# A change to a kernel

A Trainium2 kernel in raw Bass. Each change is traced through the code before it is run; then its result is given, and at the end why.

## The inputs

From the reference program:

~~~python
kernel_name = 'mk_flamingo_gated_d4_seqx_r8_2fc57e'
~~~

The reference program's inputs, by name, type and shape:

~~~text
x: float32 [4, 512, 128]
ctx_1024: float32 [4, 154, 128]
fside_Bx16xSxS2_0: float32 [4, 16, 512, 154]
mask_1x1xSxS2_ik0: int32 [1, 1, 512, 154]
g_xattn: float32 [4]
g_ffn: float32 [4]
L0_xattn_Wq: float32 [128, 128]
L0_xattn_Wk: float32 [128, 128]
L0_xattn_Wv: float32 [128, 128]
L0_xattn_Wo: float32 [128, 128]
L0_xattn_W1: float32 [512, 128]
L0_xattn_b1: float32 [512]
L0_xattn_W2: float32 [128, 512]
L0_xattn_b2: float32 [128]
L0_xattn_g1: float32 [128]
L0_xattn_be1: float32 [128]
L0_xattn_g2: float32 [128]
L0_xattn_be2: float32 [128]
L0_ffn_Wr: float32 [128, 8]
L0_ffn_W1: float32 [8, 128, 512]
L0_ffn_W3: float32 [8, 128, 512]
L0_ffn_W2: float32 [8, 512, 128]
L1_xattn_W_Q: float32 [128, 1024]
L1_xattn_W_K: float32 [128, 1024]
L1_xattn_W_V: float32 [128, 1024]
L1_xattn_W_O: float32 [1024, 128]
L1_ffn_router_w: float32 [16, 128]
L1_ffn_router_bias: float32 [16]
L1_ffn_up_proj: float32 [16, 128, 64]
L1_ffn_gate_proj: float32 [16, 128, 64]
L1_ffn_down_proj: float32 [16, 64, 128]
L1_ffn_sh_gate: float32 [128, 128]
L1_ffn_sh_up: float32 [128, 128]
L1_ffn_sh_down: float32 [128, 128]
L2_xattn_Wq: float32 [128, 128]
L2_xattn_bq: float32 [128]
L2_xattn_Wk: float32 [128, 128]
L2_xattn_bk: float32 [128]
L2_xattn_Wv: float32 [128, 128]
L2_xattn_bv: float32 [128]
L2_xattn_Wo: float32 [128, 128]
L2_xattn_bo: float32 [128]
L2_ffn_Wr: float32 [8, 128]
L2_ffn_W1: float32 [8, 128, 512]
L2_ffn_W2: float32 [8, 512, 128]
L3_xattn_Wk: float32 [128, 128]
L3_xattn_Wv: float32 [128, 128]
L3_xattn_bv: float32 [128]
L3_xattn_Wq: float32 [128, 128]
L3_xattn_bq: float32 [128]
L3_xattn_Wo: float32 [128, 128]
L3_xattn_bo: float32 [128]
L3_ffn_ln1_w: float32 [128]
L3_ffn_ln1_b: float32 [128]
L3_ffn_q_w: float32 [128, 128]
L3_ffn_q_b: float32 [128]
L3_ffn_k_w: float32 [128, 128]
L3_ffn_k_b: float32 [128]
L3_ffn_v_w: float32 [128, 128]
L3_ffn_v_b: float32 [128]
L3_ffn_o_w: float32 [128, 128]
L3_ffn_o_b: float32 [128]
L3_ffn_ln2_w: float32 [128]
L3_ffn_ln2_b: float32 [128]
L3_ffn_router_w: float32 [128, 16]
L3_ffn_fc1_w: float32 [16, 128, 512]
L3_ffn_fc1_b: float32 [16, 512]
L3_ffn_fc2_w: float32 [16, 512, 128]
L3_ffn_fc2_b: float32 [16, 128]
~~~

## The kernel

This version passes the check below. Parts that the changes do not touch are left out, as marked.

~~~python
from contextlib import ExitStack, contextmanager
import numpy as np
import concourse.bass as bass
from concourse import mybir
ALU = mybir.AluOpType
ACT = mybir.ActivationFunctionType
F32 = mybir.dt.float32
I32 = mybir.dt.int32
AX_X = mybir.AxisListType.X
P = 128
B, S, D = 4, 512, 128
NT = B * S // P
TB = S // P
S2 = 154
KM_, KR = 128, S2 - 128
H = 16
HG = 4
RR = HG * KR
# ... lines 19 to 21 left out
LOW = -3.0e38
# ... lines 23 to 30 left out
def constants():
# ... lines 32 to 52 left out
    at, cols = 0, []
# ... lines 54 to 58 left out
CONSTS = constants()
# ... lines 60 to 64 left out
class Tally:
# ... lines 66 to 71 left out
    def end(self):
        assert self.k == self.per, (self.k, self.per)
class Own:
    def __init__(self, eng, sem, base=0):
        self.eng, self.sem, self.base, self.i, self.per, self.k = eng, sem, base, 0, 0, 0
    def done(self, ins):
        ins.then_inc(self.sem, 1)
        self.k += 1
    def wait(self):
        self.eng.wait_ge(self.sem, self.i * self.per + (self.base + self.k))
    def loop(self, i, per):
        self.base, self.k, self.i, self.per = self.base + self.k, 0, i, per
    def end(self, count):
        assert self.k == self.per, (self.k, self.per)
        self.base, self.i, self.k, self.per = self.base + count * self.per, 0, 0, 0
# ... lines 87 to 103 left out
def ln_stats_vector(nc, dve, own, stats, tmp, src, var_ready, std_ready, tiles=range(NT)):
# ... lines 105 to 120 left out
def quad_attention(nc, m, c):
    nm, late = c["name"], c["late"]
    W, DK = 9, 8
    VF = H * W + 32 - W
# ... lines 125 to 127 left out
        tiles = [None] + [(b, b * TB + 3) for b in range(B)]
# ... lines 129 to 131 left out
        tiles = [(t // TB, t) for t in range(NT)]
# ... lines 133 to 137 left out
    slot, written = {}, {}
# ... lines 139 to 170 left out
    with ExitStack() as ctx:
        sb = lambda s, shape: ctx.enter_context(nc.sbuf_tensor(f"{nm}_{s}", shape, F32))
        ps = lambda s, shape: ctx.enter_context(nc.psum_tensor(f"{nm}_{s}", shape, F32))
# ... lines 174 to 179 left out
        V, Vr = sb("V", [P, B, VF]), sb("Vr", [RR, B, VF])
        mx, rin = sb("mx", [P, 2, H]), sb("rin", [P, H, 1])
# ... lines 182 to 189 left out
        psS, psT = ps("psS", [P, 4, 512]), ps("psT", [P, 2, 512])
# ... lines 191 to 197 left out
        t_full, t_done = sem("t_full"), sem("t_done")
# ... lines 199 to 206 left out
        def _(sp):
# ... lines 208 to 213 left out
            for b in range(B):
                for i in range(TB):
                    if b >= 1:
                        sp.wait_ge(t_full, slot[("z", (b - 1) * TB + i, 4)] + 1)
# ... lines 218 to 223 left out
        def _(pool):
# ... lines 225 to 234 left out
            for t in range(NTL):
# ... lines 236 to 238 left out
                if t >= 2:
                    pool.wait_ge(t_full, slot[("z", t - 2, 4)] + 1)
# ... lines 241 to 249 left out
        def _(pe):
# ... lines 251 to 255 left out
            def turn_x(n, part):
# ... lines 257 to 261 left out
                last.then_inc(t_full, 1)
            def queries(n, g):
                pe.wait_ge(t_done, slot[("x", n, 1 if late else 0)] + 1)
                bank = fill(("q", n, g))
                if g < HG:
                    pe.matmul(bank[:, 0:512], wq[:, g * P:(g + 1) * P], xnT[:, QW - 512:QW], start=True, stop=True).then_inc(t_full, 1)
# ... lines 268 to 271 left out
                last.then_inc(t_full, 1)
            def scores(t, u):
                n, k = block_of(t)
                if u == 0:
                    pe.wait_ge(t_done, slot[("q", n, HG if late else HG - 1)] + 1)
# ... lines 277 to 280 left out
                for g in (0, 1, 2) if u == 0 else (3,):
                    at = (g % 3) * S2
# ... lines 283 to 293 left out
            def turn_scores(t, g):
# ... lines 295 to 301 left out
                last.then_inc(t_full, 1)
            def values(t):
                pe.wait_ge(t_done, slot[("z", t, 4)] + 1)
# ... lines 305 to 308 left out
                for v, e in ((V, lambda h: E[:, t % 2, h]), (Vr, lambda h: Er[:, t % 2, h // HG])):
                    for g in range(HG):
                        for j in range(HG):
                            h = HG * g + j
                            for b, lo, hi in ([(tiles[t][0], 0, P)] if tiles[t] else [(b, 32 * b, 32 * b + 32) for b in range(B)]):
                                last = pe.matmul(psO[32 * j:32 * j + 32, g * P + lo:g * P + hi], v[:, b, h * W:h * W + 32], e(h)[:, lo:hi],
                                                 start=(v is V and g == 0 and lo == 0), stop=(v is Vr and g == HG - 1 and hi == P),
                                                 skip_group_check=True)
# ... lines 317 to 327 left out
            def project(t):
                for key in ("y", "y2") if tiles[t] is None else ("y",):
# ... lines 330 to 338 left out
                    for i, (o, x) in enumerate(parts):
                        last = pe.matmul(o, x, wo, start=(i == 0), stop=(not late and i == len(parts) - 1), skip_group_check=True)
                        if late:
                            last = pe.matmul(o, m.ones[0:1, :], m.row("L2_xattn_bo"), start=False, stop=(i == len(parts) - 1),
                                             skip_group_check=True)
# ... lines 344 to 346 left out
            for n in range(8):
# ... lines 348 to 350 left out
                pe.matmul(fill(("k", n))[:, 0:HK], wk[:, g * P:(g + 1) * P], ctx_all[:, half * HK:(half + 1) * HK],
                          start=True, stop=True).then_inc(t_full, 1)
# ... lines 353 to 356 left out
            for bank, rows, keys, done in ((fill(("v", 0)), P, lambda b: m.ctxT[:, b, 0:KM_], t_full),
                                           (psM[:], RR, lambda b: ctr[:, b].rearrange("p h k -> p (h k)"), vr_full)):
                for b in range(B):
                    o = bank[0:rows, b * P:(b + 1) * P]
                    last = pe.matmul(o, keys(b), wv, start=(b == 0), stop=(not late and b == B - 1), skip_group_check=True)
                    if late:
                        last = pe.matmul(o, m.ones[0:1, 0:rows], m.row("L2_xattn_bv"), start=False, stop=(b == B - 1),
                                         skip_group_check=True)
# ... lines 365 to 370 left out
            pe.wait_ge(t_done, slot[("k", 7)] + 1)
# ... lines 372 to 398 left out
        def _(act):
            def keep(key, dst, src, **kw):
                act.wait_ge(t_full, slot[key] + 1)
# ... lines 402 to 405 left out
            def keep_x(n, part):
                if n >= 1:
                    act.wait_ge(t_full, slot[("q", n - 1, HG - 1)] + 1)
# ... lines 409 to 414 left out
            def keep_queries(n, g):
# ... lines 416 to 424 left out
                else:
                    act.wait_ge(t_full, slot[("q", n, g)] + 1)
# ... lines 427 to 430 left out
            def exponentials(t, g):
# ... lines 432 to 434 left out
                act.wait_ge(t_full, slot[("z", t, g)] + 1)
# ... lines 436 to 486 left out
        def _(dve):
# ... lines 488 to 494 left out
            nc.vector.memset(V[:, :, H * W:VF], 0.0).then_inc(v_clear, 1)
# ... lines 496 to 516 left out
            def maxima(t, u):
                dve.wait_ge(s_full, 2 * t + u + 1)
                if u == 0:
                    if not late:
                        dve.wait_ge(bias_in[t % TB], 16 * (t // TB) + 16)
                    elif t >= NZ:
                        dve.wait_ge(t_full, slot[("z", t - NZ, 4)] + 1)
# ... lines 524 to 580 left out
def wide_attention(nc, m, c):
# ... lines 582 to 585 left out
    with ExitStack() as ctx:
        sb = lambda s, shape: ctx.enter_context(nc.sbuf_tensor(f"{nm}_{s}", shape, F32))
        ps = lambda s, shape: ctx.enter_context(nc.psum_tensor(f"{nm}_{s}", shape, F32))
# ... lines 589 to 591 left out
        G = sb("G", [P, B, H, S2])
        Z = sb("Z", [P, 2, H, S2])
        KT = Z[:].rearrange("p a h k -> p (a h k)").rearrange("p (j k) -> p j k", j=KB)
# ... lines 595 to 597 left out
        V = m.pair[:].rearrange("p a t d -> p (a t d)").rearrange("p (b f) -> p b f", b=B)
# ... lines 599 to 601 left out
        psS, psT, psO = ps("psS", [P, 2, 512]), ps("psT", [P, 2, 512]), ps("psO", [P, 2, 512])
# ... lines 603 to 610 left out
        t_full, t_free, o_full, o_free = sem("t_full"), sem("t_free"), sem("o_full"), sem("o_free")
# ... lines 612 to 632 left out
        def _(pool):
            for t in range(NT):
                pool.wait_ge(rin_done, t + 1)
                if t >= 2:
                    pool.wait_ge(t_full, 5 * (t - 2) + 5)
# ... lines 638 to 649 left out
        def _(pe):
# ... lines 651 to 675 left out
            for b in range(B):
                for g in range(G3):
# ... lines 678 to 682 left out
                    for j in js:
                        for a in range(2):
                            at = (j - js[0]) * S2
# ... lines 686 to 709 left out
            def turn_probs(t, k):
# ... lines 711 to 719 left out
                last.then_inc(t_full, 1)
# ... lines 721 to 767 left out
        def _(act):
# ... lines 769 to 774 left out
            for n in range(2 * B):
                act.wait_ge(v_in, n + 1)
                b, j = divmod(n, 2)
                nc.scalar.copy(V[0:KM, b, j * 512:(j + 1) * 512], kv_bank[n % 4][0:KM, :]).then_inc(v_out, 1)
# ... lines 779 to 816 left out
        def _(dve):
# ... lines 818 to 841 left out
            def reduce(t, g):
                if t >= 2:
# ... lines 844 to 846 left out
                    dve.wait_ge(t_full, 5 * (t - 2) + last_k + 1)
# ... lines 848 to 851 left out
                for h in range(hs.start, hs.stop):
                    at = (h - hs.start) * S2
# ... lines 854 to 861 left out
            def keep_probs(t, k):
# ... lines 863 to 866 left out
                dve.wait_ge(t_full, n + 1)
# ... lines 868 to 902 left out
def norm_transpose(nc, m, name, src, dst, w=None, b=None, turn=True):
    with ExitStack() as ctx:
        sb = lambda s, shape: ctx.enter_context(nc.sbuf_tensor(f"{name}_{s}", shape, F32))
        ps = lambda s, shape: ctx.enter_context(nc.psum_tensor(f"{name}_{s}", shape, F32))
# ... lines 907 to 910 left out
        x_ready, t_full, xt_ready = sem("x_ready"), sem("t_full"), sem("xt_ready")
# ... lines 912 to 916 left out
        def _(act):
            act.wait_ge(var_ready, 1)
            nc.scalar.activation(ln[:, 8], ln[:, 7], ACT.Sqrt).then_inc(std_ready, 1)
            for c in range(NT // TB if turn else 0):
                act.wait_ge(t_full, c + 1)
# ... lines 922 to 927 left out
        def _(pe):
            for t in range(NT if turn else 0):
                pe.wait_ge(x_ready, t + 1)
                last = pe.transpose(psT[:, t // TB, (t % TB) * P:(t % TB + 1) * P], dst[:, t], m.ident)
                if t % TB == TB - 1:
                    last.then_inc(t_full, 1)
# ... lines 934 to 940 left out
def mixture(nc, m, name, c):
# ... lines 942 to 946 left out
    with ExitStack() as ctx:
        sb = lambda s, shape: ctx.enter_context(nc.sbuf_tensor(f"{name}_{s}", shape, F32))
        ps = lambda s, shape: ctx.enter_context(nc.psum_tensor(f"{name}_{s}", shape, F32))
# ... lines 950 to 958 left out
        own_v, std_ready, x_ready, t_full, t_done = (sem(s) for s in ("own_v", "std_ready", "x_ready", "t_full", "t_done"))
# ... lines 960 to 987 left out
        def _(pe):
            def turn(k):
# ... lines 990 to 994 left out
                last.then_inc(t_full, 1)
# ... lines 996 to 1008 left out
            def logits():
                pe.wait_ge(t_done, TB)
                for t in range(NT):
                    last = pe.matmul(psL[:, t * E:(t + 1) * E], m.XT[:, t * P:(t + 1) * P], c["wr"], start=(t == 0), stop=(t == NT - 1),
                                     skip_group_check=True)
                last.then_inc(l_full, 1)
            def turn_comb(k):
# ... lines 1016 to 1021 left out
                last.then_inc(t_full, 1)
# ... lines 1023 to 1071 left out
        def _(act):
            nc.scalar.activation(std[:], m.mv1[:, :, 1], ACT.Sqrt, bias=m.const["eps"]).then_inc(std_ready, 1)
            def turned(k):
                act.wait_ge(t_full, k + 1)
# ... lines 1076 to 1081 left out
            def keep_comb(k):
                act.wait_ge(t_full, TB + k + 1)
# ... lines 1084 to 1115 left out
            def step(ins):
                own.done(ins)
                own.wait()
# ... lines 1119 to 1183 left out
class Route:
    def __init__(self, nc, sb, sem, m, c, bank_t, bank_l, bank_c, pay):
# ... lines 1186 to 1201 left out
        self.own = sem("route_own")
        self.var_ready, self.std_ready, self.x_ready = sem("var_ready"), sem("std_ready"), sem("x_ready")
        self.t_full, self.t_done, self.pay_done = sem("rt_full"), sem("rt_done"), sem("pay_done")
# ... lines 1205 to 1210 left out
    def step(self, ins):
        self.line.done(ins)
        self.line.wait()
# ... lines 1214 to 1217 left out
    def turn(self, pe, k):
# ... lines 1219 to 1223 left out
        last.then_inc(self.t_full, 1)
# ... lines 1225 to 1233 left out
    def positions(self, pe, k):
# ... lines 1235 to 1245 left out
        for d in range(1, TB):
            last = pe.matmul(out[:, :, d * E:TB * E], self.m.ones, chosen[:, :, 0:(TB - d) * E], start=False, stop=(d == TB - 1),
                             skip_group_check=True)
# ... lines 1249 to 1253 left out
    def deviation(self, act, k):
        ts = self.tiles(k)
        act.wait_ge(self.var_ready, k + 1)
        self.nc.scalar.activation(self.std[:, ts], self.mv[:, ts, 1], ACT.Sqrt, bias=self.m.const["eps"]).then_inc(self.std_ready, 1)
    def turned(self, act, k):
        act.wait_ge(self.t_full, k + 1)
# ... lines 1260 to 1268 left out
        last = self.nc.scalar.activation(self.e[:, 1], self.e[:, 0], ACT.Exp)
# ... lines 1270 to 1276 left out
        nc, own = self.nc, self.line
# ... lines 1278 to 1294 left out
        L, eq, rank, step = self.L, self.eq, self.rank, self.step
# ... lines 1296 to 1329 left out
    def place(self, k):
        nc, m, E, A, q, step = self.nc, self.m, self.E, self.A, self.q, self.step
# ... lines 1332 to 1343 left out
        at = q[:, 1]
        if kind != "L2":
            step(nc.vector.tensor_tensor(q[:, 2], q[:, 0], q[:, 1], ALU.add))
            at = q[:, 2]
# ... lines 1348 to 1362 left out
        nc, m, E, q, step = self.nc, self.m, self.E, self.q1, self.step
# ... lines 1364 to 1373 left out
        nc, m, wt, step = self.nc, self.m, self.wt, self.step
# ... lines 1375 to 1390 left out
class Lead0:
# ... lines 1392 to 1418 left out
    def tensor(self, pe):
# ... lines 1420 to 1437 left out
        def outputs(k):
# ... lines 1439 to 1441 left out
            for i in range(TB):
                o = self.psY[:, k % 2, i * P:(i + 1) * P]
                for j in range(4):
                    pe.matmul(o, self.h[:, k % 2, j, i * P:(i + 1) * P], self.w2[:, j], start=(i == 0 and j == 0), stop=False,
                              skip_group_check=True)
# ... lines 1447 to 1472 left out
    def scalar(self, act):
        nc, m, route = self.nc, self.m, self.route
        act.wait_ge(self.gg_ready, 1)
        nc.scalar.activation(self.std1[:], m.mv1[:, :, 1], ACT.Sqrt, bias=m.const["eps"]).then_inc(self.std1_ready, 1)
# ... lines 1477 to 1489 left out
        def deviation2(k):
            ts = slice(k * TB, (k + 1) * TB)
            act.wait_ge(self.var2_ready, k + 1)
            nc.scalar.activation(self.std[:, ts], self.mv[:, ts, 1], ACT.Sqrt, bias=m.const["eps"]).then_inc(self.std2_ready, 1)
# ... lines 1494 to 1515 left out
        own = route.line
# ... lines 1517 to 1558 left out
class Lead2:
# ... lines 1560 to 1563 left out
        self.total, self.used, self.end = sb("total", [P, 8]), sb("used", [P, 8]), sb("end", [P, 8])
# ... lines 1565 to 1602 left out
    def blocks(self, dve):
        nc, m, step, E = self.nc, self.m, self.route.step, 8
        used, end, w, w2, be = self.used, self.end, self.w, self.w2, self.be
# ... lines 1606 to 1742 left out
def routed_experts(nc, m, name, c):
# ... lines 1744 to 1760 left out
    with ExitStack() as ctx:
        sb = lambda s, shape: ctx.enter_context(nc.sbuf_tensor(f"{name}_{s}", shape, F32))
        ps = lambda s, shape: ctx.enter_context(nc.psum_tensor(f"{name}_{s}", shape, F32))
# ... lines 1764 to 1777 left out
        t_full, t_free = sem("t_full"), sem("t_free")
# ... lines 1779 to 1790 left out
        def _(sp):
# ... lines 1792 to 1808 left out
            with sp.Fori(0, EB // U - 1) as i:
                for u in range(U):
                    at = lambda a: a[bass.ds(i * U + (U + u), 1)].rearrange(
                        "o p f -> p (o f)" if len(a.shape) == 3 else "o p j f -> p (o j) f")
                    sp.wait_ge(y_free, i * UC + ((u + 1) * CH + 2))
                    sp.dma_start(xs[:, u], at(slots_in)).then_inc(x_in[u], 16)
# ... lines 1815 to 1820 left out
        def _(act):
            lead.scalar(act)
            with act.Fori(0, EB // U) as i:
                a = Tally(N, i)
                def turned(k):
                    tiles = units[k][2]
                    act.wait_ge(t_full, i * UC + (k + 1))
# ... lines 1828 to 1849 left out
        def _(pe):
# ... lines 1851 to 1859 left out
            with pe.Fori(0, EB // U) as i:
                a = Tally(N, i)
                def turn(k):
# ... lines 1863 to 1868 left out
                    last.then_inc(t_full, 1)
# ... lines 1870 to 1883 left out
                def outputs(k):
# ... lines 1885 to 1887 left out
                    for t in range(tiles):
                        for j in range(J):
                            last = pe.matmul(psY[:, k % 2, t * P:(t + 1) * P], h[:, k % 2, j, t * P:(t + 1) * P], w2[:, u, j],
                                             start=(t == 0 and j == 0), stop=(t == tiles - 1 and j == J - 1),
                                             skip_group_check=True)
# ... lines 1893 to 1967 left out
def block_experts(nc, m, name, c):
    J, U, R = 4, 8, 4
# ... lines 1970 to 1973 left out
    with ExitStack() as ctx:
        sb = lambda s, shape: ctx.enter_context(nc.sbuf_tensor(f"{name}_{s}", shape, F32))
        ps = lambda s, shape: ctx.enter_context(nc.psum_tensor(f"{name}_{s}", shape, F32))
# ... lines 1977 to 1986 left out
        t_full, t_free, a_full, a_free = sem("t_full"), sem("t_free"), sem("a_full"), sem("a_free")
# ... lines 1988 to 1992 left out
        def all_back(eng):
            for q in range(R):
                eng.wait_ge(back[q], 16 * len(range(q, NBLOCKS, R)))
        @block.sync
        def _(sp):
# ... lines 1998 to 2000 left out
            for n in range(NBLOCKS):
# ... lines 2002 to 2005 left out
                sp.dma_start(w1[:, u], c["w1"][bass.ds(e, 1)].rearrange("o p f -> p (o f)")).then_inc(w_in[u], 16)
# ... lines 2007 to 2017 left out
        def _(act):
            lead.scalar(act)
            def turned(n):
                act.wait_ge(t_full, n + 1)
# ... lines 2022 to 2036 left out
        def _(pe):
            lead.tensor(pe)
            def turn(n):
# ... lines 2040 to 2042 left out
                pe.transpose(psT[:, n % 2, 0:P], xs[:, n % U, 0:D], m.ident).then_inc(t_full, 1)
# ... lines 2044 to 2085 left out
        def _(pool):
            pool.wait_ge(m.wiped, 64)
            for g in range(TB):
                pool.wait_ge(route.slots_ready, g + 1)
                pool.wait_ge(route.pay_done, g + 1)
                for t in range(g * TB, (g + 1) * TB):
                    for k in range(2):
                        pool.indirect_dma_start(slots, bass.IndirectOffsetOnAxis(ap=m.slot_to[:, k, t:t + 1], axis=0), pay[:, k, t],
                                                None, bounds_check=NS - 1, oob_is_err=False).then_inc(m.scattered, 16)
            for n in range(NBLOCKS):
                q = n % R
                pool.wait_ge(y_free, n + 1)
                pool.indirect_dma_start(results, bass.IndirectOffsetOnAxis(ap=home[:, q], axis=0), ys[:, q], None,
                                        bounds_check=2 * NT * P - 1, oob_is_err=False).then_inc(back[q], 16)
def add_layer(nc, m, name, src, gate, w=None, b=None):
    with ExitStack() as ctx:
# ... lines 2102 to 2107 left out
        def _(dve):
            own = Own(dve, own_v)
            if w is not None:
# ... lines 2111 to 2115 left out
def single_head(nc, m):
    nm, w = "L3x", m.w
    SC = 1.0 / float(np.sqrt(np.float32(D)))
    BK = B * S2
    with ExitStack() as ctx:
        sb = lambda s, shape: ctx.enter_context(nc.sbuf_tensor(f"{nm}_{s}", shape, F32))
        ps = lambda s, shape: ctx.enter_context(nc.psum_tensor(f"{nm}_{s}", shape, F32))
# ... lines 2123 to 2125 left out
        KT, G, V, Vr = sb("KT", [P, BK]), sb("G", [P, BK]), sb("V", [P, B, D]), sb("Vr", [KR, B, D])
# ... lines 2127 to 2130 left out
        psX, psS, psP, psPr = ps("psX", [P, 512]), ps("psS", [P, 2, 512]), ps("psP", [P, 512]), ps("psPr", [P, 512])
# ... lines 2132 to 2146 left out
        def _(act):
            for k, c in enumerate(parts):
                act.wait_ge(k_full, k + 1)
                nc.scalar.copy(KT[:, c], psS[:, k, 0:c.stop - c.start]).then_inc(k_done, 1)
            act.wait_ge(v_full, 1)
            nc.scalar.copy(V[:], psK[:].rearrange("p (b d) -> p b d", d=D)).then_inc(v_done, 1)
# ... lines 2153 to 2159 left out
            for s in range(-1, B + 1):
# ... lines 2161 to 2171 left out
                if 0 <= s < B:
                    act.wait_ge(m_ready, s + 1)
                    for t in range(TB):
                        nc.scalar.activation(pr[:, s % 2, t], psS[:, t // 2, (t % 2) * S2:(t % 2 + 1) * S2], ACT.Exp, scale=SC,
# ... lines 2176 to 2182 left out
        def _(pe):
            for k, c in enumerate(parts):
                pe.matmul(psS[:, k, 0:c.stop - c.start], w["L3_xattn_Wk"][:], ctx_all[:, c], start=True, stop=True).then_inc(k_full, 1)
            for r, bank, lo, hi in ((P, psK, 0, KM_), (KR, psY, KM_, S2)):
                for b in range(B):
                    o = bank[0:r, b * D:(b + 1) * D]
                    pe.matmul(o, m.ctxT[:, b, lo:hi], w["L3_xattn_Wv"][:], start=(b == 0), stop=False, skip_group_check=True)
                    last = pe.matmul(o, m.ones[0:1, 0:r], m.row("L3_xattn_bv"), start=False, stop=(b == B - 1), skip_group_check=True)
# ... lines 2191 to 2198 left out
            for s in range(-1, B + 2):
                if 0 <= s < B:
# ... lines 2201 to 2203 left out
                    for t in range(TB):
                        o = psS[:, t // 2, (t % 2) * S2:(t % 2 + 1) * S2]
                        keys = slice(s * S2, (s + 1) * S2)
                        pe.matmul(o, xnT[:, s % 2, t * P:(t + 1) * P], G[:, keys], start=(t % 2 == 0), stop=False, skip_group_check=True)
                        pe.matmul(o, bqr[:], KT[:, keys], start=False, stop=(t % 2 == 1), skip_group_check=True).then_inc(s_full, 1)
# ... lines 2209 to 2224 left out
                if 0 <= s - 2:
# ... lines 2226 to 2228 left out
                    for t in range(TB):
                        o = psY[:, t * P:(t + 1) * P]
                        pe.matmul(o, OT[:, t * P:(t + 1) * P], w["L3_xattn_Wo"][:], start=(t == 0), stop=False, skip_group_check=True)
                        last = pe.matmul(o, m.ones[0:1, :], m.row("L3_xattn_bo"), start=False, stop=(t == TB - 1), skip_group_check=True)
                    last.then_inc(y_full, 1)
                if 0 <= s - 1 < B:
# ... lines 2235 to 2237 left out
                    pe.matmul(psO[:], V[:, s - 1], PT[:], start=True, stop=False)
                    pe.matmul(psO[:], Vr[:, s - 1], PTr[:], start=False, stop=True).then_inc(o_full, 1)
        @block.vector
        def _(dve):
# ... lines 2242 to 2248 left out
            for s in range(B + 2):
                if s < B:
                    p = s % 2
                    dve.wait_ge(s_full, TB * (s + 1))
                    own.done(nc.vector.tensor_reduce(nmx[:, p].rearrange("p (a t) -> p a t", a=2),
                                                     psS[:, :, 0:2 * S2].rearrange("p a (t k) -> p a t k", k=S2), AX_X, ALU.max))
# ... lines 2255 to 2265 left out
def self_attention(nc, m, d):
    nm, w = "L3s", m.w
    BF = mybir.dt.bfloat16
    DH = D // H
    TR = 9 * DH
    SC = 1.0 / float(np.sqrt(8.0))
    q_parts = nc.dram_tensor("q_parts", (3, 3, P, NT * P), BF).ap()
    k_parts = nc.dram_tensor("k_parts", (3, P, NT * P), BF).ap()
    max_parts = nc.dram_tensor("max_parts", (B * HG, 3, HG, S), BF).ap()
    with ExitStack() as ctx0:
        VW = H * (DH + 1) + 24
        V = ctx0.enter_context(nc.sbuf_tensor(f"{nm}_V", [P, NT, VW], F32))
        Vh = V[:, :, 0:H * (DH + 1)].rearrange("p t (h d) -> p t h d", d=DH + 1)
        with ExitStack() as ctx:
# ... lines 2280 to 2282 left out
            ps = ctx.enter_context(nc.psum_tensor(f"{nm}_psP", [P, 2, 512], F32))
            psV = ctx.enter_context(nc.psum_tensor(f"{nm}_psV", [P, 2, 512], F32))
            parts = sb("parts", [P, 2, 3, NT * P], BF)
# ... lines 2286 to 2292 left out
            def _(pe):
# ... lines 2294 to 2300 left out
                for c in range(C):
                    if c >= 2:
                        pe.wait_ge(v_done, c - 1)
                    for t in range(TB):
                        o = psV[:, c % 2, t * P:(t + 1) * P]
                        tt = c * TB + t
                        pe.matmul(o, m.XT[:, tt * P:(tt + 1) * P], w["L3_ffn_v_w"][:], start=(t == 0), stop=False, skip_group_check=True)
                        last = pe.matmul(o, m.ones[0:1, :], m.row("L3_ffn_v_b"), start=False, stop=(t == TB - 1), skip_group_check=True)
                    last.then_inc(v_full, 1)
            @block.scalar
            def _(act):
# ... lines 2312 to 2327 left out
                for c in range(C):
                    act.wait_ge(v_full, c + 1)
                    nc.scalar.copy(Vh[:, c * TB:(c + 1) * TB, :, 0:DH],
                                   psV[:, c % 2].rearrange("p (t h d) -> p t h d", h=H, d=DH)).then_inc(v_done, 1)
            @block.vector
            def _(dve):
                nc.vector.tensor_scalar(qb[:], m.col("L3_ffn_q_b"), SC, None, ALU.mult).then_inc(qb_ready, 1)
                nc.vector.memset(Vh[:, :, :, DH:DH + 1], 1.0)
                nc.vector.memset(V[:, :, H * (DH + 1):VW], 0.0)
# ... lines 2337 to 2350 left out
                for i in range(3):
                    sp.dma_start(q_parts[i].rearrange("j p t -> p j t"), parts[:, 0, i:i + 1].broadcast_to([P, 3, NT * P])
                                 ).then_inc(stored, 16)
                sp.wait_ge(lo_ready, 2 * C)
                sp.dma_start(k_parts.rearrange("s p t -> p s t"), parts[:, 1]).then_inc(stored, 16)
                sp.wait_ge(stored, 64)
        with ExitStack() as ctx:
            sb = lambda s, shape, dt=F32: ctx.enter_context(nc.sbuf_tensor(f"{nm}_{s}", shape, dt))
# ... lines 2359 to 2365 stand in the diff
            MT = sb("MT", [3 * HG, 2, S], BF)
            EO = {0: 0, 1: S, 3: 2 * S - P, 2: 2 * S}
            EW = 2 * S + 2 * P
            E = sb("E", [P, 2, HG, EW])
            VW4 = 3 * (DH + 1) + 32
            VG = sb("VG", [P, 2, TB, VW4])
            OG, rin = sb("OG", [P, S]), sb("rin", [P, TB, HG, 1])
            psS, psT, psO, psM = ps("psS", [P, 3, 512]), ps("psT", [P, 3, 512]), ps("psO", [P, 512]), ps("psM", [P, 512])
            own_v, const_ready = sem("own_v2"), sem("const_ready")
            ones_in, max_out, stack_in, max_in = sem("ones_in"), sem("max_out"), [sem(f"stack_in{u}") for u in range(4)], [sem("max_in0"), sem("max_in1")]
            s_full, s_free, t_full, t_free = sem("s_full"), sem("s_free"), sem("t_full"), sem("t_free")
            mp_ready, tm_full, tm_done = sem("mp_ready"), sem("tm_full"), sem("tm_done")
            vg_ready, av_full, og_done, to_full = sem("vg_ready"), sem("av_full"), sem("og_done"), sem("to_full")
            rin_done, divided = sem("rin_done"), sem("divided")
            block = ctx.enter_context(nc.Block())
            NGR = B * HG
# ... lines 2382 to 2384 left out
            def place(group, width):
                at, out = 0, []
                for t in group:
                    out.append((t, at, width(t)))
                    at += width(t)
                return out
            class At:
                def __init__(self, i, r):
                    self.i, self.r = i, r
                    self.slot, self.par, self.hg, self.b = r % 4, r % 2, r % 4, i + r // 4
                def __add__(self, k):
                    return At(self.i, self.r + k)
                def exists(self):
# ... lines 2398 to 2412 stand in the diff
                clear_last(m, sp)
                def stacks(g):
                    cols = bass.ds(g.b * S, S) if not isinstance(g.b, int) else slice(g.b * S, (g.b + 1) * S)
                    heads = slice(g.hg * HG, (g.hg + 1) * HG)
                    sp.dma_start(QS[0:TR, g.slot], q_parts.rearrange("i j (d h) t -> (i j d) h t", h=H)[:, heads, cols]
                                 ).then_inc(stack_in[g.slot], 16)
                    for i in range(3):
                        sp.dma_start(KS[3 * i * DH:3 * (i + 1) * DH, g.slot],
                                     k_parts.rearrange("s (d h) t -> (s d) h t", h=H)[:, heads, cols]
                                     ).then_inc(stack_in[g.slot], 16)
                def maxima_to(g):
                    sp.wait_ge(tm_done, g.n(1, 1))
                    at = max_parts[bass.ds(g.n(1, 0), 1)] if not isinstance(g.i, int) else max_parts[g.r:g.r + 1]
                    sp.dma_start(at.rearrange("o s h t -> (o s h) t"), MT[:, g.par]).then_inc(max_out, 16)
                    sp.wait_ge(max_out, g.n(16, 16))
                    sp.dma_start(QS[TR:TR + 3, g.slot], at.rearrange("o s h t -> (o s) h t")).then_inc(max_in[g.par], 16)
                for g in range(2):
                    stacks(At(0, g))
                sp.wait_ge(const_ready, 1)
                for u in range(4):
                    sp.dma_start(KS[TR:TR + 3, u], onesb[:]).then_inc(ones_in, 16)
# ... lines 2434 to 2454 stand in the diff
                pe.sem_inc(t_free, 3)
                pe.sem_inc(av_full, 2)
                pe.sem_inc(og_done, 1)
                pe.sem_inc(to_full, 1)
                pe.sem_inc(divided, 1)
                pe.wait_ge(const_ready, 1)
                def scores(g, h):
                    if h == 0:
                        pe.wait_ge(stack_in[g.slot], g.b * ND + ND)
                    for k, group in enumerate(SG):
# ... lines 2465 to 2474 stand in the diff
                        pe.wait_ge(max_in[g.par], g.i * 32 + 16 * (g.r // 2 + 1))
                    for k, group in enumerate(TG):
                        pe.wait_ge(t_free, g.n(12, 3 * h + k + 1))
                        tiles = place(group, lambda t: (TB - t) * P)
                        for n, (t, at, wd) in enumerate(tiles):
                            pe.matmul(psT[:, k, at:at + wd], KS[0:TR + 3, g.slot, h, t * P:(t + 1) * P], QS[0:TR + 3, g.slot, h, t * P:S],
                                      start=(n == 0), stop=False, skip_group_check=True)
                            last = pe.matmul(psT[:, k, at:at + P], identb[:], triub[:], start=False,
                                             stop=(n == len(tiles) - 1), skip_group_check=True)
                        last.then_inc(t_full, 1)
                def values(g, j):
                    if j == 0:
                        pe.wait_ge(t_free, g.n(12, 15))
                        pe.wait_ge(vg_ready, g.n(1, 1))
                        pe.wait_ge(og_done, g.n(1, 1))
                    for h in range(HG):
                        last = pe.matmul(psO[32 * h:32 * h + 32, j * P:S], VG[:, g.par, j, h * (DH + 1):h * (DH + 1) + 32],
                                         E[:, g.par, h, EO[j]:EO[j] + S - j * P], start=(j == 0), stop=(j == TB - 1),
                                         skip_group_check=True)
                    if j == TB - 1:
                        last.then_inc(av_full, 1)
                def turn_maxima(g):
# ... lines 2497 to 2499 left out
                    for t in range(TB):
                        last = pe.transpose(psM[0:3 * HG].bitcast(BF)[:, t * P:(t + 1) * P], mparts[:, t].rearrange("p s h -> p (s h)"), identb[:])
                    last.then_inc(tm_full, 1)
                def turn_outputs(g):
                    pe.wait_ge(og_done, g.n(1, 2))
                    pe.wait_ge(tm_done, g.n(1, 4) if not isinstance(g.i, int) else min(g.r + 4, NGR))
# ... lines 2506 to 2509 left out
                def step(g):
                    for h in range(HG):
                        if (g + 2).exists():
                            scores(g + 2, h)
                        if h == 1 and (g + 1).exists():
                            turn_maxima(g + 1)
                        if h == 2 and (g + -2).exists():
                            turn_outputs(g + -2)
                        if (g + -1).exists():
                            values(g + -1, h)
                        if g.exists():
# ... lines 2521 to 2527 stand in the diff
                    if h == 0:
                        act.wait_ge(av_full, g.n(1, 1))
                    for k, group in enumerate(TG):
                        act.wait_ge(t_full, g.n(12, 3 * h + k + 1))
                        wd = sum((TB - t) * P for t in group)
                        nc.scalar.activation(E[:, g.par, h, EO[group[0]]:EO[group[0]] + wd], psT[:, k, 0:wd], ACT.Exp
                                             ).then_inc(t_free, 1)
                def step(g):
                    for h in range(HG):
                        if h == 1 and (g + 1).exists():
                            x = g + 1
                            act.wait_ge(tm_full, x.n(1, 1))
                            if not isinstance(x.i, int) or x.r >= 2:
                                act.wait_ge(max_in[x.par], x.i * 32 + 16 * (x.r // 2))
                            nc.scalar.copy(MT[:, x.par], psM[0:3 * HG].bitcast(BF)[:, 0:S]).then_inc(tm_done, 1)
                        if h == 3 and (g + -1).exists():
                            x = g + -1
                            act.wait_ge(av_full, x.n(1, 3))
                            act.wait_ge(to_full, x.n(1, 1))
# ... lines 2547 to 2566 stand in the diff
                    if not isinstance(g.i, int) or g.r >= 1:
                        dve.wait_ge(tm_full, g.n(1, 0))
                    own.done(nc.vector.tensor_scalar(mr[:, 0], mx[:], -1.0, None, ALU.mult))
                    own.wait()
                    own.done(nc.vector.tensor_copy(mparts[:, :, 0], mr[:, 0]))
                    own.wait()
                    own.done(nc.vector.tensor_tensor(mr[:, 1], mr[:, 0], mparts[:, :, 0], ALU.subtract))
                    own.wait()
# ... lines 2575 to 2578 left out
                def divide(g):
# ... lines 2580 to 2582 left out
                    nc.vector.reciprocal(rin[:], out[:, :, :, DH:DH + 1]).then_inc(rin_done, 1)
                    dve.wait_ge(rin_done, g.n(1, 1))
                    rows = bass.ds(g.b * TB, TB) if not isinstance(g.b, int) else slice(g.b * TB, (g.b + 1) * TB)
                    dst = m.X1[:, rows, g.hg * HG * DH:(g.hg + 1) * HG * DH].rearrange("p t (h d) -> p t h d", d=DH)
                    nc.vector.tensor_tensor(dst, out[:, :, :, 0:DH], rin[:].broadcast_to([P, TB, HG, DH]), ALU.mult
                                            ).then_inc(divided, 1)
                def step(g):
                    for h in range(HG):
                        if (g + 2).exists():
                            maxima(g + 2, h)
                        if h == 3 and (g + -2).exists():
# ... lines 2594 to 2605 stand in the diff
                               wv=w["L0_xattn_Wv"][:], wo=w["L0_xattn_Wo"][:]))
    early.close()
    routed_experts(nc, m, "L0f", dict(w1=d["L0_ffn_W1"], w3=d["L0_ffn_W3"], w2=d["L0_ffn_W2"], act=ACT.Silu, U=4, chunks=[3, 2],
                                      key="L0", head=Lead0, lead=dict(kind="L0", E=8, gate=4, wr=w["L0_ffn_Wr"][:], w1=d["L0_xattn_W1"],
                                                                      b1=d["L0_xattn_b1"], w2=d["L0_xattn_W2"])))
    if upto == 1: return
    wide_attention(nc, m, dict(name="L1", gate=1, clear=["L2", "L3"],
                               wq=w["L1_xattn_W_Q"][:], wk=w["L1_xattn_W_K"][:], wv=w["L1_xattn_W_V"][:],
# ... lines 2614 to 2645 left out
INPUTS = {
# ... lines 2647 to 2649 left out
    "mask_1x1xSxS2_ik0": lambda a: a.reshape(S, S2),
# ... lines 2651 to 2681 left out
def setup(nc, ctx, m, d, early):
    sb = lambda s, shape: ctx.enter_context(nc.sbuf_tensor(s, shape, F32))
# ... lines 2684 to 2688 left out
    const = sb("const", list(CONSTS.shape))
    m.const = {}
    for name, (at, w) in CONST.items():
        m.const[name] = const[:, at:at + w]
    m.ident, m.ones, m.rest = (m.const[k] for k in ("ident", "ones", "rest"))
    rows, cols = sb("rows", [P, len(ROWS), D]), sb("cols", [P, len(COLS)])
    m.row = lambda s: rows[0:1, ROWS.index(s), :]
# ... lines 2696 to 2716 left out
        shape = list(d[k].shape)
# ... lines 2718 to 2722 left out
    m.ctx_in, m.x_in, m.near_in, m.q_in, m.v_in, gates_in = (
        ctx.enter_context(nc.semaphore(s)) for s in ("ctx_in", "x_in", "near_in", "q_in", "v_in", "gates_in"))
    m.later = ([(m.maski[:], m.mask.rearrange("(i p) k -> p i k", p=P)), (const[:, NEAR:], d["consts"][:, NEAR:]), (cols[:], d["cols"]),
# ... lines 2726 to 2729 left out
    with nc.Block() as block:
# ... lines 2731 to 2742 left out
        def _(act):
            act.dma_start(m.early["L0_xattn_Wk"][:], d["L0_xattn_Wk"]).then_inc(m.ctx_in, 16)
            act.dma_start(const[:, 0:NEAR], d["consts"][:, 0:NEAR]).then_inc(m.near_in, 16)
# ... lines 2746 to 2755 left out
def kernel(**inputs):
# ... lines 2757 to 2772 left out
    return r.results[0]["out"].reshape(B, S, D)
~~~

## The check

Each version is built for the chip and then run in the instruction-level simulator with its race detector on. The run must end, and the outputs must be finite and agree with the reference within bounds. A version can fail by a data race, a semaphore race, a deadlock, NaN or inf, wrong values, a read of memory that it has not written, or a refusal by the build. The simulator fills memory that was never written with NaN and refuses most reads of bytes that still belong to an earlier tile.

## Change 1, to the kernel above

~~~diff
--- before.py
+++ after.py
@@ -2359,7 +2359,8 @@
             ps = lambda s, shape: ctx.enter_context(nc.psum_tensor(f"{nm}_{s}", shape, F32))
             sem = ctx.enter_context(stage(nc, m, nm))
             QS, KS = sb("QS", [TR + 3, 4, HG, S], BF), sb("KS", [TR + 3, 4, HG, S], BF)
-            identb, trilb, triub = sb("identb", [P, P], BF), sb("trilb", [P, P], BF), sb("triub", [P, P], BF)
+            trilw, masked = sb("trilw", [P, S]), sb("masked", [P, 3, S])
+            identb, triub = sb("identb", [P, P], BF), sb("triub", [P, P], BF)
             onesb = sb("onesb", [3, HG, S], BF)
             mx, mr = sb("mx", [P, TB, HG]), sb("mr", [P, 2, TB, HG])
             mparts = sb("mparts", [P, TB, 3, HG], BF)
@@ -2398,15 +2399,8 @@
                     return not isinstance(self.i, int) or 0 <= self.r < NGR
                 def n(self, per, add):
                     return self.i * (4 * per) + (self.r * per + add)
-            def over_steps(eng, step, around=lambda i: None):
-                for g in range(-2, 2):
-                    step(At(0, g))
-                with eng.Fori(0, (NGR - 4) // 4) as i:
-                    around(i)
-                    for r in range(2, 6):
-                        step(At(i, r))
-                around(None)
-                for g in range(NGR - 2, NGR + 2):
+            def over_steps(step):
+                for g in range(-2, NGR + 2):
                     step(At(0, g))
             @block.sync
             def _(sp):
@@ -2434,21 +2428,19 @@
                 for g in range(2, 4):
                     stacks(At(0, g))
                 maxima_to(At(0, 0))
-                with sp.Fori(0, (NGR - 4) // 4) as i:
-                    for r in range(4):
-                        maxima_to(At(i, r) + 1)
-                        sp.wait_ge(t_full, At(i, r).n(12, 12))
-                        stacks(At(i, r) + 4)
+                for r in range(NGR - 4):
+                    maxima_to(At(0, r + 1))
+                    sp.wait_ge(t_full, At(0, r).n(12, 12))
+                    stacks(At(0, r + 4))
                 for g in range(NGR - 3, NGR):
                     maxima_to(At(0, g))
             @block.gpsimd
             def _(pool):
-                with pool.Fori(0, B) as i:
-                    for r in range(4):
-                        g = At(i, r)
-                        pool.wait_ge(av_full, g.n(1, 1))
-                        nc.gpsimd.tensor_copy(VG[:, g.par], V[:, bass.ds(i * TB, TB), r * HG * (DH + 1):r * HG * (DH + 1) + VW4]
-                                              ).then_inc(vg_ready, 1)
+                for r in range(NGR):
+                    g = At(0, r)
+                    pool.wait_ge(av_full, g.n(1, 1))
+                    at = (r % 4) * HG * (DH + 1)
+                    nc.gpsimd.tensor_copy(VG[:, g.par], V[:, g.b * TB:(g.b + 1) * TB, at:at + VW4]).then_inc(vg_ready, 1)
             @block.tensor
             def _(pe):
                 pe.sem_inc(s_free, 3)
@@ -2465,10 +2457,8 @@
                         pe.wait_ge(s_free, g.n(12, 3 * h + k + 1))
                         tiles = place(group, lambda t: (t + 1) * P)
                         for n, (t, at, wd) in enumerate(tiles):
-                            pe.matmul(psS[:, k, at:at + wd], QS[0:TR, g.slot, h, t * P:(t + 1) * P], KS[0:TR, g.slot, h, 0:wd],
-                                      start=(n == 0), stop=False, skip_group_check=True)
-                            last = pe.matmul(psS[:, k, at + wd - P:at + wd], identb[:], trilb[:], start=False,
-                                             stop=(n == len(tiles) - 1), skip_group_check=True)
+                            last = pe.matmul(psS[:, k, at:at + wd], QS[0:TR, g.slot, h, t * P:(t + 1) * P], KS[0:TR, g.slot, h, 0:wd],
+                                             start=(n == 0), stop=(n == len(tiles) - 1), skip_group_check=True)
                         last.then_inc(s_full, 1)
                 def shifted(g, h):
                     if h == 0:
@@ -2521,7 +2511,7 @@
                             if isinstance(g.i, int) and g.r == 0 and h == 0:
                                 pe.wait_ge(ones_in, 64)
                             shifted(g, h)
-                over_steps(pe, step)
+                over_steps(step)
             @block.scalar
             def _(act):
                 def exponentials(g, h):
@@ -2547,20 +2537,22 @@
                             nc.scalar.copy(OG[:], psO[:]).then_inc(og_done, 1)
                         if g.exists():
                             exponentials(g, h)
-                over_steps(act, step)
+                over_steps(step)
             @block.vector
             def _(dve):
                 own = Own(dve, own_v)
                 own.done(nc.vector.memset(onesb[:], 1.0))
                 own.done(nc.vector.tensor_copy(identb[:], m.ident))
-                own.done(nc.vector.tensor_copy(trilb[:], m.const["tril"]))
+                own.done(nc.vector.memset(trilw[:, 0:S - P], 0.0))
+                own.done(nc.vector.tensor_copy(trilw[:, S - P:S], m.const["tril"]))
                 own.wait()
                 nc.vector.tensor_copy(triub[:], m.const["triu"]).then_inc(const_ready, 1)
                 def maxima(g, h):
                     for k, group in enumerate(SG):
                         dve.wait_ge(s_full, g.n(12, 3 * h + k + 1))
                         for t, at, wd in place(group, lambda t: (t + 1) * P):
-                            last = nc.vector.tensor_reduce(mx[:, t, h:h + 1], psS[:, k, at:at + wd], AX_X, ALU.max)
+                            last = nc.vector.tensor_tensor_reduce(masked[:, k, at:at + wd], psS[:, k, at:at + wd], trilw[:, S - wd:S], 1.0, LOW,
+                                                                  ALU.add, ALU.max, mx[:, t, h:h + 1])
                         last.then_inc(s_free, 1)
                 def cut_maxima(g):
                     dve.wait_ge(s_free, g.n(12, 15))
@@ -2594,12 +2586,7 @@
                             divide(g + -2)
                     if (g + 2).exists():
                         cut_maxima(g + 2)
-                def around(i):
-                    if i is not None:
-                        own.loop(i, 16)
-                    else:
-                        own.end((NGR - 4) // 4)
-                over_steps(dve, step, around)
+                over_steps(step)
 def stage_list(nc, m, d, out, upto, early):
     w = m.w
     quad_attention(nc, m, dict(name="L0", late=False, clear=["L0"], wq=m.early["L0_xattn_Wq"][:], wk=m.early["L0_xattn_Wk"][:],
~~~

### Trace

1. The hunks, in diff order.
 - (a) `trilb` (bf16 [P,P]) goes; `trilw` (fp32 [P,S]) and `masked` (fp32 [P,3,S]) come.
 - (b) `over_steps` loses its `Fori` and `around`, and becomes `range(-2, NGR + 2)`.
 - (c) The sync loop is unrolled; it touches `max_parts`, `QS`, `KS`, `t_full`.
 - (d) The gpsimd loop is unrolled; it touches `VG`, `V`, `av_full`, `vg_ready`.
 - (e) `scores` drops the `identb`/`trilb` matmul on `psS` and moves `stop`.
 - (f) The tensor and scalar callers change.
 - (g) The vector queue fills `trilw`, and `maxima` uses `tensor_tensor_reduce` with `masked`.
 - (h) `own.loop` and `own.end` go.

2. Space for (a). Added per partition: 2048 + 6144 bytes; removed: 256; net 7936. The large tiles printed for this stage are `QS` and `KS` at 16384 bytes each, `E` at 2·4·1280·4 = 40960 and `V` at 16·168·4 = 10752. Weights and module tiles are not all printed, so the total cannot be formed. The growth is small against the roughly 208 KiB usable that the Trainium skill gives on its SBUF page. PSUM stays at 3+3+1+1 = 8 banks.

3. Trips for (b). `NGR = B * HG` = 16. The old order was r = -2..1, then three trips of r = 2..5 with i = 0, 1, 2, covering 2..13, then 14..17. The new range is -2..17, the same twenty steps. Every `At` now has i = 0, so `n(per, add)` is r·per + add, equal to the old value at global group 4i + r. `exists` takes the integer branch, `0 <= self.r < NGR`, so r = -2, -1, 16 and 17 skip their work.

4. Does an `isinstance(g.i, int)` branch change a middle wait? At r = 6, `max_in[g.par]` on the tensor queue waits 16·(6//2+1) = 64: parity 0 has loaded groups 0, 2, 4, 6, four loads. The stack wait is `g.b * ND + ND` with b = 1, the second load of slot 2. `turn_outputs` waits `min(g.r + 4, NGR)`: for r = 6 it is 10, the old dynamic value; for r = 15 it is 16. The scalar queue's `x.r >= 2` test gives 16·3 = 48 at r = 6, so the previous three parity-0 loads are complete. `cut_maxima` waits `tm_full` at 6. The branches agree with the loop form.

5. Sync queue. The old loop ran i = 0..2, r = 0..3; the new one runs r = 0..11. Trip 0: maxima of 1, wait `t_full` 12, stacks of 4. Trip 6: maxima of 7, wait 84, stacks of 10. Trip 11: maxima of 12, wait 144, stacks of 15. The tail does maxima 13..15. Could the stacks of r+4 overwrite slot r%4 while it is read? `t_full` at 12r+12 follows the last `shifted` matmul of group r, and the `scores` of r came earlier on the same queue. The Trainium skill states on its PSUM page that matmuls start and complete in program order, so the reads are over. The suspicion closes.

6. Gpsimd queue. r = 0..15 waits `av_full` at r+1. The counter starts at 2, so r = 2 needs one `values` completion, group 0, which frees `VG` parity 0. Columns: `at` = 36·(r%4), at most 108, plus `VW4` = 59 gives 167, inside 168. Rows are `g.b*4` to `g.b*4+4`, 12..16 at the last. The bytes match the old dynamic slice.

7. The removed matmul. A full accumulation bank must still hold correct scores. `SG` itself is left out, but three banks and widths of 128..512 allow a two-tile group of 384+128. `start=(n == 0)` clears the bank's bits; the second tile's columns are disjoint and get overwritten, and `stop` falls on the last. `last` now carries `s_full` from the only matmul per tile. `identb` is still written and used by `shifted` and the transposes of `turn_maxima`.

8. Mask geometry. Old: `trilb` added on columns at+wd-P..at+wd. New: `trilw[:, S - wd:S]`. For t = 0, wd = 128 reads columns 384..512, the tril block. For t = 2, wd = 384 reads 128..512: 256 zeros, then tril. For t = 3, 384 zeros, then tril. The diagonal block lands in the same place. The values of `tril` are left out, but the same constant was added before, now in fp32; the max seed is `LOW` = -3.0e38, finite.

9. Who writes `trilw`? `memset(trilw[:, 0:S - P])` writes 0..384 and the copy writes 384..512; together they cover it. Four `own.done` calls precede `own.wait()`, which waits 4, so both land before the first `maxima`. The matmul side still sees `identb` and `triub` through `const_ready`.

10. Operand legality. `psS` is the only PSUM input and `trilw` the only SBUF tensor input, fp32; the Trainium skill's PSUM page allows one PSUM tensor input on VectorE. The output is SBUF fp32 of the same width, and the accumulator goes to `mx[:, t, h:h + 1]`, [P,1]. The builder's signature for `tensor_tensor_reduce` is not printed; the positional order of out, two inputs, scale, seed, two operations and accumulator is consistent, but no printed line confirms it.

11. Is `masked[:, k]` overwritten unordered at the next h? For (h=1, k=0) of group 0, the tensor queue waits `s_free` at 4; three were granted up front, so one real increment is needed, that of (h=0, k=0). Then `s_full` rises and the vector queue waits on it at 4. The old write is therefore ordered before the new one through the tensor queue. Within a bank, two tiles use disjoint `at`. Nothing reads `masked`.

12. Is `mx` complete before `cut_maxima`? `s_free` at 12r+15, minus the initial 3, means all twelve banks of group r are reduced, and the increment rides the reducing instruction. The next group's write of `mx` follows the `own.wait()` after the `mr` negation. That closes both directions.

13. `Own` without `loop`: i = 0, per = 0, base = 0, so `wait` targets k, which grows by one per `done`. The first wait is 4 and later ones continue from there. The counts agree with the increments.

14. Weighing. The unrolled values equal the loop's, the mask lands on the same columns, and each new tile is written before it is read. The riskiest new access is the write to `masked[:, k, at:at + wd]`, reused every head; the line that closes it is `pe.wait_ge(s_free, g.n(12, 3 * h + k + 1))` followed by the `s_full` wait. The residual doubt is the new instruction's build and the unseen SBUF total. The forecast is a pass.

Verdict before the run: it passes the check (chance of passing: 85 in 100).

### Result

The version passed the check. It also gave the right result on a Trainium2 chip.

## Why change 1 passed

A near version failed with a data race:

~~~text
RaceCondition: Single-core race (core 0)
WRITE(L3s_masked) without proper synchronization with prior op WRITE(L3s_masked) which is DVE instruction #2443, but this WRITE is only synchronized with DVE instructions through #2442.
[cut]
~~~

From that version to this one:

~~~diff
--- before.py
+++ after.py
@@ -2360,5 +2360,5 @@
             sem = ctx.enter_context(stage(nc, m, nm))
             QS, KS = sb("QS", [TR + 3, 4, HG, S], BF), sb("KS", [TR + 3, 4, HG, S], BF)
-            trilw, masked = sb("trilw", [P, S]), sb("masked", [P, S])
+            trilw, masked = sb("trilw", [P, S]), sb("masked", [P, 3, S])
             identb, triub = sb("identb", [P, P], BF), sb("triub", [P, P], BF)
             onesb = sb("onesb", [3, HG, S], BF)
@@ -2552,5 +2552,5 @@
                         dve.wait_ge(s_full, g.n(12, 3 * h + k + 1))
                         for t, at, wd in place(group, lambda t: (t + 1) * P):
-                            last = nc.vector.tensor_tensor_reduce(masked[:, 0:wd], psS[:, k, at:at + wd], trilw[:, S - wd:S], 1.0, LOW,
+                            last = nc.vector.tensor_tensor_reduce(masked[:, k, at:at + wd], psS[:, k, at:at + wd], trilw[:, S - wd:S], 1.0, LOW,
                                                                   ALU.add, ALU.max, mx[:, t, h:h + 1])
                         last.then_inc(s_free, 1)
~~~

The easiest place to break is `masked`, an output that nothing reads but every `tensor_tensor_reduce` writes. Writes on one vector queue are not thereby ordered for the checker. The near version's message shows this: a WRITE of `L3s_masked` was synchronized only through DVE instruction #2442, while the prior write was #2443. That rule comes from the message. The Trainium skill's vector page agrees in kind, for read-after-write: the drain between vector instructions is no visibility fence.

In the near version every tile wrote `masked[:, 0:wd]`, so any two tiles overlap, including tiles of neighbouring banks, and within a group no wait between two consecutive writes covers the earlier one. The message gives no id for the later write; likely it is a nearby tile of the same head.

Here `masked[:, k, at:at + wd]` gives each tile of one head its own bytes: `k` separates banks, `at` separates tiles in a bank. The same bytes return only at the next head. There `pe.wait_ge(s_free, g.n(12, 3 * h + k + 1))` holds the matmul until that bank's earlier reductions are done. For group 0, h = 1, k = 0 it waits 4, three of them granted by `pe.sem_inc(s_free, 3)`. The vector queue then waits `s_full` at 4. For h = 0 of the next group the wait is 13, which needs ten real increments, the tenth being h = 3, k = 0.

The trace in hindsight. The forecast was right, and for the right cause. Step 11 decided it: disjoint `at` within a bank, and `s_free` then `s_full` between heads; step 14 named this write as the riskiest. Step 7 guessed a 384+128 grouping because `SG` is left out, and step 8 took `tril` unseen. Steps 2 and 10 left the SBUF total and the builder's acceptance of `tensor_tensor_reduce` open; the result settles both, and the chip run, reported separately, settles the numbers there.

To carry over. When a vector reduction gains a full-size scratch output, check that consecutive instructions with no covering wait or explicit drain between them write disjoint bytes of it, and that each reuse of the same bytes lies behind an explicit drain or a semaphore chain covering the earlier write, even if nothing reads them.
